# A change to a kernel

A Trainium2 kernel in raw Bass. Each change is traced through the code before it is run; then its result is given, and at the end why.

## The inputs

From the reference program:

~~~python
kernel_name = 'mk_conv_attn_hybrid_d4_conv_nchw128_r4_6cc230'
~~~

The reference program's inputs, by name, type and shape:

~~~text
x: float32 [32, 32, 16, 16]
L0_conv_g: float32 [32]
L0_conv_w_qkv: float32 [384, 32]
L0_conv_mem_kv: float32 [2, 4, 32, 4]
L0_conv_w_out: float32 [32, 128]
L0_conv_b_out: float32 [32]
L1_conv_weight_comp: float32 [32, 169]
L1_conv_kpe: float32 [1, 1, 51, 51]
L2_attn_v_matrix: float32 [4, 8, 1, 32, 32]
L2_attn_q_matrix: float32 [4, 8, 1, 32, 32]
L2_ffn_router_w: float32 [32, 8]
L2_ffn_router_b: float32 [8]
L2_ffn_expert_w: float32 [8, 32, 32]
L2_ffn_expert_b: float32 [8, 32]
L3_attn_Wq: float32 [32, 32]
L3_attn_bq: float32 [32]
L3_attn_Wk: float32 [32, 32]
L3_attn_bk: float32 [32]
L3_attn_Wv: float32 [32, 32]
L3_attn_bv: float32 [32]
L3_attn_Wu: float32 [32, 64]
L3_attn_bu: float32 [64]
L3_attn_pos_w: float32 [1023]
L3_attn_ln_gamma: float32 [64]
L3_attn_ln_beta: float32 [64]
L3_attn_Wf: float32 [64, 32]
L3_attn_bf: float32 [32]
L3_ffn_ffn_w1: float32 [33, 19, 32, 128]
L3_ffn_ffn_b1: float32 [33, 19, 128]
L3_ffn_ffn_w2: float32 [33, 19, 128, 32]
L3_ffn_ffn_b2: float32 [33, 19, 32]
L3_ffn_wq: float32 [33, 19, 32, 32]
L3_ffn_wk: float32 [33, 19, 32, 32]
L3_ffn_wv: float32 [33, 19, 32, 32]
L3_ffn_wo: float32 [33, 19, 32, 32]
L3_ffn_attn_mask: bool [33, 19]
L3_ffn_ffn_mask: bool [33, 19]
~~~

## The kernel

This version passes the check below. Parts that the changes do not touch are left out, as marked.

~~~python
import concourse.bass as bass
import numpy as np
from concourse import mybir
from contextlib import ExitStack
F32 = mybir.dt.float32
BF16 = mybir.dt.bfloat16
I32 = mybir.dt.int32
ALU = mybir.AluOpType
ACT = mybir.ActivationFunctionType
AXX = mybir.AxisListType.X
B, C, H, W = 32, 32, 16, 16
N = H * W
J, G = 4, 8
S = N // 128
COLS = G * N
CH = 512
# ... lines 17 to 21 left out
KS, CONV_P = 51, 13
R = H - 1
# ... lines 24 to 28 left out
AH, AHD = 4, 8
NB, NOPS, HID = 33, 19, 128
EARLY = 128 + 2 * 23 * W + 384 + C + MEM + 128 + MEM + 2 + CONV_P ** 2
# ... lines 32 to 36 left out
def gather_squares(pe, m, bank, sq, g, first, final):
    for q in range(QN):
        mm = pe.matmul(m.ps[32 * q:32 * q + 32, bank, 0:NQ], m.gather[:, g, :],
                       sq[:, g * N + q * NQ:g * N + (q + 1) * NQ], start=first, stop=final)
# ... lines 41 to 58 left out
    for _ in range(n):
        pe.matmul(m.ps[:, bank, :], m.ident[:, :], m.lasting[:, 0:CH], start=True, stop=True)
def token_norm(m, sem, name, parts, outs, eps, mean_w, gamma=None, ready=None):
# ... lines 62 to 71 left out
    ps = m.ps
    sq = [m.tmpA, m.tmpB]
# ... lines 74 to 123 left out
def instance_norm(nc, m, sem, name, src, dst, src_loaded, beside_sp, first_act=None, beside_pool=None, then_act=None,
# ... lines 125 to 130 left out
    with nc.Block() as block:
        @block.vector
        def _(dve):
# ... lines 134 to 143 left out
            for g in range(G):
                c = slice(g * N, (g + 1) * N)
                dve.tensor_scalar(dst[:, c], src[:, c], m.bag[:, 2 * g:2 * g + 1], m.inv8[:, g:g + 1],
# ... lines 147 to 166 left out
def linear_attention(nc, m, sem):
    ps = m.ps
# ... lines 169 to 194 left out
    turned_copied = sem("la_turned_copied")
# ... lines 196 to 217 left out
    def rows_of(j):
        return slice(32 * j, 32 * j + 32)
    def tokens(u):
        return slice(u * 128, (u + 1) * 128)
# ... lines 222 to 230 left out
    with nc.Block() as block:
        @block.tensor
        def _(pe):
# ... lines 234 to 236 left out
            for k in range(NCH):
                pe.wait_ge(squared, k + 1)
                for g in (2 * k, 2 * k + 1):
                    mm = gather_squares(pe, m, 4, m.tmpB, g, g == 0, g == G - 1)
# ... lines 241 to 290 left out
            def context(first, end):
                for bank, b0, b1 in W2_BANKS:
                    for b in range(max(first, b0), min(end, b1)):
                        g, j = divmod(b, J)
# ... lines 295 to 326 left out
            pe.wait_ge(turned_copied, 1)
# ... lines 328 to 357 left out
        def _(dve):
            own = sem("la_dve")
            dve.tensor_tensor(m.wobd[:, :].rearrange("p (h c) -> p h c", h=HEADS),
                              m.wo[:, None, :].broadcast_to([128, HEADS, C]),
                              m.blkone[:, 0:128:C].unsqueeze(2).broadcast_to([128, HEADS, C]),
                              ALU.mult).then_inc(wo_spread, 1)
            dve.tensor_reduce(m.small[:, 0:1], m.memk[:, :], AXX, ALU.max).then_inc(own, 1)
            dve.tensor_scalar(m.gs[:, :], m.gcol[:, :], float(C) ** 0.5, None, ALU.mult).then_inc(own, 1)
            dve.wait_ge(own, 2)
# ... lines 367 to 376 left out
            for k in range(NCH):
                c = slice(k * CH, (k + 1) * CH)
# ... lines 379 to 389 left out
            def subtract_maxima(u):
                dve.tensor_reduce(by_head(q_stat(m.qmax, u)), q_bank(u), AXX, ALU.max).then_inc(qmax_ready, 1)
                dve.wait_ge(qmax_ready, u + 1)
                dve.tensor_tensor(q_unit(u), q_bank(u),
                                  by_head(q_stat(m.qmax, u)).unsqueeze(3).broadcast_to([128, J, HEADS, DH]),
                                  ALU.subtract).then_inc(qsub_done, 1)
            def invert_sums(u):
                dve.wait_ge(qexp_done, u + 1)
                dve.tensor_reduce(by_head(q_stat(m.qsum, u)), q_unit(u), AXX, ALU.add).then_inc(qsum_ready, 1)
                dve.wait_ge(qsum_ready, u + 1)
                dve.reciprocal(q_stat(m.qinv, u), q_stat(m.qsum, u)).then_inc(qinv_ready, 1)
            def sum_context(n):
                bank, b0, b1 = W2_BANKS[n]
                dve.wait_ge(w2_ready, n + 1)
                dve.tensor_tensor(m.w2sum[:, b0:b1, :], ps[:, bank, 0:(b1 - b0) * 33].rearrange("p (b c) -> p b c", c=33),
                                  m.kmem[:, b0:b1, :], ALU.add).then_inc(w2_summed, 1)
            for r in range(NCH):
                dve.wait_ge(q_ready, r + 1)
                for i in range(RND):
                    subtract_maxima(RND * r + i)
                    if r == 0 and i == 0:
                        dve.wait_ge(turned, 1)
                        dve.tensor_copy(m.kmrow[:, :], ps[:, 4, 0:64].bitcast(BF16)).then_inc(turned_copied, 1)
# ... lines 413 to 428 left out
            dve.tensor_tensor(m.w2[:, :, :], m.w2sum[:, :, 0:C],
                              m.ksum[:, :, None].broadcast_to([128, B, C]), ALU.mult).then_inc(w2_scaled, 1)
            for k in range(NCH):
                c = slice(k * CH, (k + 1) * CH)
                dve.wait_ge(out_ready, k + 1)
                dve.scalar_tensor_tensor(m.x[:, c], ps[:, k, :], m.bout[:, 0:1], m.x[:, c],
                                         ALU.add, ALU.add).then_inc(added, 1)
        @block.scalar
        def _(act):
            for k in range(NCH):
                c = slice(k * CH, (k + 1) * CH)
                act.activation(m.tmpB[:, c], m.z[:, c], ACT.Square).then_inc(squared, 1)
# ... lines 441 to 444 left out
            def copy_values(u):
                i = u % RND
                act.activation(m.vtok1[u][:, :, :, 0:C],
                               ps[:, 4:8, i * 128:(i + 1) * 128].rearrange("p j (h c) -> p j h c", h=HEADS),
                               ACT.Copy).then_inc(v_copied, 1)
# ... lines 450 to 456 left out
            def copy_queries(u):
                g, s = divmod(u, S)
                act.wait_ge(qt_ready, u + 1)
                act.activation(qf[:, :, :].rearrange("p (j g) n -> p j g n", j=J)[:, :, g, s * 128:(s + 1) * 128],
                               ps[:, 7 - u % 2, :].rearrange("p (j n) -> p j n", j=J), ACT.Copy).then_inc(qt_copied, 1)
# ... lines 462 to 492 left out
        @block.sync
        def _(sp):
            sp.wait_ge(classes, CLASSES)
            sp.dma_start(m.scratch_w, m.wclass[:, :, :]).then_inc(m.classes_stored, 16)
            sp.wait_ge(m.classes_stored, 16)
            for half, dst in enumerate((m.bl, m.br)):
                for q in range(8):
                    src = bass.AP(tensor=m.scratch_w.tensor, offset=m.scratch_w.offset + (q + half) * (2 * R + 1),
                                  ap=[[1, W], [CLASSES * (2 * R + 1), C], [1, W]])
                    sp.dma_start(dst[16 * q:16 * q + 16, :, :], src).then_inc(m.loaded_classes, 16)
        @block.gpsimd
        def _(pool):
            built = sem("la_pool")
            pool.tensor_copy(m.identb[:, :], m.ident[:, :]).then_inc(built, 1)
            pool.memset(m.memvo[:, :, C:C + 1], 1.0).then_inc(built, 1)
            pool.memset(m.kparts[:, :, :], 0.0).then_inc(built, 1)
            for u in range(UN):
                last = pool.memset(m.vtok1[u][:, :, :, C:C + 1], 1.0)
            last.then_inc(ones_set, 1)
            wc = m.wcomp[:, :].rearrange("c (a b) -> c a b", a=CONV_P)
            for q, (lo, hi) in enumerate(CLASS_SPANS):
                n = hi - lo + 1
                pool.tensor_copy(m.wclass[:, :, R - hi:R - lo + 1],
                                 wc[:, CLASS0:CLASS0 + CLASSES, CLASS0 + q:CLASS0 + q + 1]
                                 .broadcast_to([C, CLASSES, n])).then_inc(classes, 1)
            km = m.kmax[:, :].rearrange("p (j g) -> p j g", j=J)
            left = m.kleft[:, :].rearrange("p (j g) -> p j g", j=J)
            part = [m.kparts[:, :, i:3 * G:3] for i in range(3)]
            pool.wait_ge(built, 3)
            pool.wait_ge(km_ready, 1)
            pool.tensor_copy(part[0], km).then_inc(parts, 1)
            pool.wait_ge(parts, 1)
            pool.tensor_tensor(left, km, part[0], ALU.subtract).then_inc(parts, 1)
            pool.wait_ge(parts, 2)
            pool.tensor_copy(part[1], left).then_inc(parts, 1)
            pool.wait_ge(parts, 3)
            pool.tensor_tensor(part[2], left, part[1], ALU.subtract).then_inc(parts, 1)
            pool.wait_ge(f_done, 1)
            pool.wait_ge(w2mem_copied, 1)
            for half in range(2):
                g = slice(half * G // 2, (half + 1) * G // 2)
                pool.tensor_tensor(m.kmem[:, half * B // 2:(half + 1) * B // 2, :].rearrange("p (g j) c -> p g j c", j=J),
                                   m.kfac[:, :].rearrange("p (j g) -> p g j", j=J)[:, g, :].unsqueeze(3)
                                   .broadcast_to([128, G // 2, J, 33]),
                                   m.w2mem[:, None, None, :].broadcast_to([128, G // 2, J, 33]),
                                   ALU.mult).then_inc(memterm, 1)
            for u in range(UN):
                pool.wait_ge(qinv_ready, u + 1)
                pool.tensor_tensor(q_unit(u), q_unit(u), by_head(q_stat(m.qinv, u)).unsqueeze(3)
                                   .broadcast_to([128, J, HEADS, DH]), ALU.mult).then_inc(qnorm_done, 1)
def peripheral_convolution(nc, m, sem, d):
    ps = m.ps
    zt = m.tmpA
    T = m.big
    yt_ready = sem("cv_zt_ready")
    yt_copied = sem("cv_zt_copied")
    t_ready = sem("cv_t_ready")
    t_copied_a = sem("cv_t_copied_a")
    t_copied_v = sem("cv_t_copied_v")
    turned = sem("cv_turned")
    turned_copied = sem("cv_turned_copied")
    made = sem("cv_made")
# ... lines 555 to 564 stand in the diff
            sp.wait_ge(turned_copied, 1)
            last = d.pos_w.shape[0] - 1
# ... lines 567 to 581 stand in the diff
                for i in range(4):
                    t = 4 * q + i
                    mm = pe.transpose(ps[:, q, i * 128:(i + 1) * 128], m.z[:, t * 128:(t + 1) * 128], m.ident[:, :])
# ... lines 585 to 616 stand in the diff
        @block.scalar
        def _(act):
            for q in range(NCH):
                act.wait_ge(yt_ready, q + 1)
# ... lines 621 to 646 stand in the diff
def linear_transformer(nc, m, sem):
    ps = m.ps
    zt = m.tmpA
    HALVES = range(2)
    GH = G // 2
    def pair(name):
        return [sem(f"lt_{name}_{hf}") for hf in HALVES]
    zt_ready = sem("lt_zt_ready")
    zt_copied = sem("lt_zt_copied")
    g_ready = pair("g_ready")
    g_masked = pair("g_masked")
    p_ready = pair("p_ready")
    p_copied = pair("p_copied")
    m_ready = pair("m_ready")
    a_made = pair("a_made")
    abd_made = pair("abd_made")
    r_ready = pair("r_ready")
    r_copied = pair("r_copied")
    wt_ready = pair("wt_ready")
    wt_copied = pair("wt_copied")
    wbd_made = pair("wbd_made")
    w_ready = pair("w_ready")
    w_copied = pair("w_copied")
    out_ready = sem("lt_out_ready")
    added = sem("lt_added")
    gbd, abd = m.gbd, m.abd
    def half(t, hf):
        return t[:, GH * hf:GH * hf + GH]
    def bank_mw(hf):
        return ps[:, 4 + 2 * hf, 0:GH * 32]
    def bank_rg(hf):
        return ps[:, 5 + 2 * hf, 0:GH * 32]
    def by_batch(t):
        return t.rearrange("p (g d) -> p g d", g=GH)
    def spread(dve, dst, src):
        return dve.tensor_tensor(dst.rearrange("p g (j c) -> p g j c", j=J),
                                 src.unsqueeze(2).broadcast_to([128, GH, J, 32]),
                                 m.blkone[:, :].rearrange("p (j c) -> p j c", j=J).unsqueeze(1)
                                 .broadcast_to([128, GH, J, 32]), ALU.mult)
    norm = token_norm(m, sem, "ln1", [m.x], [m.z], EPS_T, m.blkmean)
    with nc.Block() as block:
        @block.tensor
        def _(pe):
            norm.pe(pe)
            for q in range(NCH):
                pe.wait_ge(norm.done, max(q + 1, BANKS_FREE))
                for i in range(4):
                    t = 4 * q + i
                    mm = pe.transpose(ps[:, q, i * 128:(i + 1) * 128], m.z[:, t * 128:(t + 1) * 128], m.ident[:, :])
                mm.then_inc(zt_ready, 1)
            for g in range(G):
                if g % 2 == 0:
                    pe.wait_ge(zt_copied, g // 2 + 1)
                for s in range(S):
                    t = 2 * g + s
                    mm = pe.matmul(ps[:, 5 + 2 * (g // GH), (g % GH) * 128:(g % GH) * 128 + 128],
                                   zt[:, t * 128:(t + 1) * 128], zt[:, t * 128:(t + 1) * 128],
                                   start=(s == 0), stop=(s == S - 1))
                if g % GH == GH - 1:
                    mm.then_inc(g_ready[g // GH], 1)
            for L in range(LAYERS):
                for hf in HALVES:
# ... lines 709 to 714 left out
                for hf in HALVES:
# ... lines 716 to 718 left out
                    for h in range(ZHEADS):
                        mm = pe.matmul(bank_mw(hf), m.qbd[:, L, h, :], half(m.pmat, hf)[:, :, h * 32:(h + 1) * 32],
                                       start=(h == 0), stop=(h == ZHEADS - 1))
                    mm.then_inc(m_ready[hf], 1)
                for hf in HALVES:
                    pe.wait_ge(abd_made[hf], L + 1)
                    if L < LAYERS - 1:
                        for g in range(GH):
                            mm = pe.matmul(bank_rg(hf)[:, g * 32:(g + 1) * 32], half(gbd, hf)[:, g, :],
                                           half(m.amat, hf)[:, g, :], start=True, stop=True)
                        mm.then_inc(r_ready[hf], 1)
                    for g in range(GH):
                        mm = pe.matmul(bank_mw(hf)[:, g * 32:(g + 1) * 32], half(abd, hf)[:, g, :],
                                       half(m.wt, hf)[:, g, :], start=True, stop=True)
                    mm.then_inc(wt_ready[hf], 1)
                if L < LAYERS - 1:
                    for hf in HALVES:
                        pe.wait_ge(r_copied[hf], L + 1)
                        for g in range(GH):
                            mm = pe.matmul(bank_rg(hf)[:, g * 32:(g + 1) * 32], half(abd, hf)[:, g, :],
                                           half(m.rmat, hf)[:, g, :], start=True, stop=True)
                        mm.then_inc(g_ready[hf], 1)
            for hf in HALVES:
                pe.wait_ge(wbd_made[hf], 1)
                for g in range(GH):
                    mm = pe.transpose(ps[:, hf, g * 128:(g + 1) * 128], half(abd, hf)[:, g, :], m.ident[:, :])
# ... lines 745 to 753 left out
        def _(dve):
            norm.dve(dve)
            for hf in HALVES:
                dve.wait_ge(g_ready[hf], 1)
                dve.tensor_tensor(half(gbd, hf), by_batch(ps[:, 5 + 2 * hf, :]),
                                  m.blkone[:, None, :].broadcast_to([128, GH, 128]), ALU.mult).then_inc(g_masked[hf], 1)
            for L in range(LAYERS):
                for hf in HALVES:
# ... lines 762 to 764 left out
                    dve.scalar_tensor_tensor(half(m.amat, hf), by_batch(bank_mw(hf)), 1.0 / (N * ZHEADS),
                                             m.ident32[:, None, :].broadcast_to([128, GH, 32]),
                                             ALU.mult, ALU.add).then_inc(a_made[hf], 1)
                    dve.wait_ge(a_made[hf], L + 1)
                    spread(dve, half(abd, hf), half(m.amat, hf)).then_inc(abd_made[hf], 1)
                if L < LAYERS - 1:
                    for hf in HALVES:
                        dve.wait_ge(g_ready[hf], L + 2)
                        spread(dve, half(gbd, hf), by_batch(bank_rg(hf))).then_inc(g_masked[hf], 1)
            for hf in HALVES:
                dve.wait_ge(wt_copied[hf], LAYERS)
                spread(dve, half(abd, hf), half(m.wt, hf)).then_inc(wbd_made[hf], 1)
            for hf in HALVES:
                dve.wait_ge(w_ready[hf], 1)
                dve.tensor_copy(half(gbd, hf).rearrange("p g d -> p (g d)"), ps[:, hf, :]).then_inc(w_copied[hf], 1)
            for k in range(NCH):
                c = slice(k * CH, (k + 1) * CH)
                dve.wait_ge(out_ready, k + 1)
                dve.tensor_tensor(m.x[:, c], m.x[:, c], ps[:, (2, 3, 4, 6)[k], :], ALU.add).then_inc(added, 1)
        @block.scalar
        def _(act):
            norm.act(act)
            for q in range(NCH):
                act.wait_ge(zt_ready, q + 1)
                act.activation(zt[:, q * CH:(q + 1) * CH], ps[:, q, :], ACT.Copy).then_inc(zt_copied, 1)
            for L in range(LAYERS):
                for q in range(NCH):
                    hf = q // (NCH // 2)
                    act.wait_ge(p_ready[hf], NCH // 2 * L + q % (NCH // 2) + 1)
                    act.activation(m.pmat[:, 2 * q:2 * q + 2, :].rearrange("p g d -> p (g d)"), ps[:, q, :],
                                   ACT.Copy).then_inc(p_copied[hf], 1)
                for hf in HALVES:
                    if L < LAYERS - 1:
                        act.wait_ge(r_ready[hf], L + 1)
                        act.activation(half(m.rmat, hf), by_batch(bank_rg(hf)), ACT.Copy).then_inc(r_copied[hf], 1)
                    act.wait_ge(wt_ready[hf], L + 1)
                    act.activation(half(m.wt, hf), by_batch(bank_mw(hf)), ACT.Copy).then_inc(wt_copied[hf], 1)
def mixture_of_experts(nc, m, sem):
    ps = m.ps
    z = m.z
    NT = G * S * J
# ... lines 806 to 822 left out
    with nc.Block() as block:
# ... lines 824 to 870 left out
        def add(dve, k):
            c = slice(k * CH, (k + 1) * CH)
            dve.wait_ge(out_ready, 2 * (k + 1))
            dve.tensor_tensor(m.x[:, c], m.x[:, c], ps[:, 6 + k % 2, :], ALU.add).then_inc(added, 1)
        @block.vector
        def _(dve):
# ... lines 877 to 884 left out
            bc = [128, NT, E]
            st = m.stat
            dve.wait_ge(logits_ready, 1)
            step(dve.tensor_tensor(l, lots(ps[:, 0, :]), m.rb[:, None, :].broadcast_to(bc), ALU.add))
            step(dve.tensor_reduce(st[:, 0, :], l, AXX, ALU.max))
            rank = m.rank[:, None, :].broadcast_to(bc)
            step(dve.tensor_tensor(l, l, st[:, 0, :].unsqueeze(2).broadcast_to(bc), ALU.subtract))
            step(dve.scalar_tensor_tensor(k, l, 0.0, rank, ALU.is_ge, ALU.mult))
            step(dve.tensor_reduce(st[:, 1, :], k, AXX, ALU.max))
            step(dve.tensor_tensor(one, k, st[:, 1, :].unsqueeze(2).broadcast_to(bc), ALU.is_equal))
            step(dve.scalar_tensor_tensor(k, one, -3.0e38, l, ALU.mult, ALU.add))
            step(dve.tensor_reduce(st[:, 3, :], k, AXX, ALU.max))
            step(dve.tensor_tensor(k, k, st[:, 3, :].unsqueeze(2).broadcast_to(bc), ALU.is_ge))
            step(dve.tensor_tensor(k, k, rank, ALU.mult))
            step(dve.tensor_reduce(st[:, 1, :], k, AXX, ALU.max))
            step(dve.tensor_tensor(sel, k, st[:, 1, :].unsqueeze(2).broadcast_to(bc), ALU.is_equal))
            step(dve.tensor_tensor(sel, sel, one, ALU.add))
            dve.wait_ge(exp_done, 1)
            step(dve.tensor_tensor(sel, sel, lots(m.elg), ALU.mult))
            step(dve.tensor_reduce(st[:, 1, :], sel, AXX, ALU.add))
            step(dve.reciprocal(st[:, 2, :], st[:, 1, :]))
            step(dve.tensor_tensor(sel, sel, st[:, 2, :].unsqueeze(2).broadcast_to(bc), ALU.mult))
# ... lines 907 to 916 left out
            for w in range(NW):
# ... lines 918 to 923 left out
                if w % E == E - 1 and k >= 1:
                    add(dve, k - 1)
            add(dve, NCH - 1)
        @block.scalar
        def _(act):
# ... lines 929 to 932 left out
            for h in range(2):
                act.wait_ge(gt_ready, h + 1)
                act.activation(m.gt[:, h * 1024:(h + 1) * 1024], gt_ps[:, h * 1024:(h + 1) * 1024],
                               ACT.Copy).then_inc(gt_copied, 1)
# ... lines 937 to 939 left out
def squared_attention(nc, m, sem):
    ps = m.ps
# ... lines 942 to 944 left out
    exact = [m.tmpB, m.rstd]
# ... lines 946 to 961 left out
    order = [(g, h, jp) for g in range(G) for h in range(AH) for jp in range(2)]
    NU = len(order)
# ... lines 964 to 966 left out
    def rows_of(j):
        return slice(32 * j, 32 * j + 32)
# ... lines 969 to 971 left out
    with nc.Block() as block:
        @block.tensor
        def _(pe):
# ... lines 975 to 988 left out
            def scores(u0):
                g, h, _ = order[u0]
# ... lines 991 to 997 left out
                for s in range(S):
                    at = g * N + s * 128
                    for u in (u0, u0 + 1):
                        for k in range(2):
                            rows = rows_of(2 * order[u][2] + k)
# ... lines 1003 to 1011 left out
            def values(u0):
                g, h, _ = order[u0]
# ... lines 1014 to 1021 left out
                for s in range(S):
                    at = 0 if s == 0 else N
                    for k in range(2):
                        for u in (u0, u0 + 1):
                            j = 2 * order[u][2] + k
# ... lines 1027 to 1037 left out
        def _(dve):
            norm.dve(dve)
            def mask_queries(k, h):
                if h == 0:
                    dve.wait_ge(silu_done, k + 1)
                c = slice(k * CH, (k + 1) * CH)
# ... lines 1044 to 1051 left out
            for k in range(NCH):
                dve.wait_ge(v_ready, k + 1)
                dve.tensor_tensor(vtok[:, k * CH:(k + 1) * CH].rearrange("p (a d) -> p a d", d=32),
                                  ps[:, NCH + k, :].rearrange("p (a d) -> p a d", d=32),
                                  m.bv[:, None, :].broadcast_to([128, 16, 32]), ALU.add).then_inc(v_biased, 1)
            for u in range(NU):
# ... lines 1058 to 1060 left out
                dve.tensor_tensor(diagonal(u),
                                  ps[:, 2 * (u % 3):2 * (u % 3) + 2, :]
                                  .rearrange("p k (d n) -> p k d n", n=128)[:, :, 0:3:2, :],
                                  m.causal[:, None, None, :].broadcast_to([128, 2, 2, 128]),
# ... lines 1065 to 1073 left out
        def _(act):
            norm.act(act)
            for x in range(2):
                for k in range(NCH):
                    c = slice(k * CH, (k + 1) * CH)
# ... lines 1079 to 1081 left out
            def silu_values(k):
                c = slice(k * CH, (k + 1) * CH)
# ... lines 1084 to 1091 left out
            def spread_values(first, end):
                act.wait_ge(v_done, end)
                t = slice(4 * J * first, 4 * J * end)
                for h in range(AH):
                    c = slice(AHD * h, AHD * (h + 1))
                    act.activation(vm[:, t, h, c], vtok[:, first * CH:end * CH].rearrange("p (t d) -> p t d", d=32)[:, :, c],
                                   ACT.Copy).then_inc(v_spread, 1)
# ... lines 1099 to 1126 left out
    last_norm = token_norm(m, sem, "ln4", [m.x], [m.h], EPS_T, m.blkmean,
                           ready=lambda eng, k: eng.wait_ge(summed, NCH + k + 1))
    with nc.Block() as block:
        @block.tensor
        def _(pe):
            norm.pe(pe)
            for w, (i, _) in enumerate(both):
# ... lines 1134 to 1137 left out
            for k in range(NCH):
                pe.wait_ge(gated, NCH + k + 1)
                for i, part in enumerate((m.sa, m.pa)):
# ... lines 1141 to 1145 left out
        def _(dve):
            norm.dve(dve)
            for w, (i, part) in enumerate(both):
                for k in range(NCH):
                    c = slice(k * CH, (k + 1) * CH)
                    dve.wait_ge(norm.shifted, 2 * k + i + 1)
                    dve.wait_ge(u_ready, NCH * w + k + 1)
                    dve.scalar_tensor_tensor(part[:, c], ps[:, 4 * w + k, :], m.bu[:, i:i + 1], part[:, c],
                                             ALU.add, ALU.mult).then_inc(gated, 1)
            for k in range(NCH):
                c = slice(k * CH, (k + 1) * CH)
                dve.tensor_tensor(m.x[:, c], m.x[:, c], z[:, c], ALU.add).then_inc(summed, 1)
            for k in range(NCH):
                c = slice(k * CH, (k + 1) * CH)
                dve.wait_ge(relu_done, k + 1)
                dve.wait_ge(summed, k + 1)
                dve.tensor_tensor(m.x[:, c], m.x[:, c], m.tmpB[:, c], ALU.add).then_inc(summed, 1)
            last_norm.dve(dve)
        @block.scalar
        def _(act):
            norm.act(act)
            for k in range(NCH):
                act.wait_ge(f_ready, k + 1)
                act.activation(m.tmpB[:, k * CH:(k + 1) * CH], ps[:, k, :], ACT.Relu,
                               bias=m.bf[:, 0:1]).then_inc(relu_done, 1)
            last_norm.act(act)
def next_codes(dve, m, made, prod, n=0):
# ... lines 1173 to 1177 left out
    dve.scalar_tensor_tensor(m.nextcode[:, :], m.revop[:, :], float(SPAN), m.nextcode[:, :],
                             ALU.mult, ALU.add).then_inc(made, 1)
    dve.wait_ge(made, n + 3)
    return n + 3
def routed_blocks(nc, m, sem):
    ps = m.ps
    h = m.h
    m_ps = ps[:, 7, 0:N // 2].bitcast(BF16)
    ut, vtok = m.tmpA, m.tmpB
# ... lines 1187 to 1201 left out
    def rows_of(j):
        return slice(32 * j, 32 * j + 32)
# ... lines 1204 to 1207 left out
    def state(eng, name, regs, p):
        eng.wait_ge(go[name], 1)
        eng.reg_load(regs, m.state[0:1, 4 * p:4 * p + 3])
        eng.sem_clear(go[name])
    def running(eng, regs):
        return eng.snap(regs[0]) < NB
    def in_turns(eng, regs, body, turns=2):
        def others(i):
            with eng.If(running(eng, regs)):
# ... lines 1217 to 1219 left out
            with eng.Else():
                eng.nop()
        with eng.While(lambda: running(eng, regs)):
            body(0)
            others(1)
    def registers(eng, name):
        return [eng.alloc_register(f"{name}_{r}") for r in ("step", "op", "code")]
    with nc.Block() as block:
        @block.sync
        def _(sp):
            regs = registers(sp, "sp")
            sp.dma_start(m.atab[:, :], m.d_atab).then_inc(tables, 16)
            def body(p):
# ... lines 1233 to 1237 left out
                with sp.If(sp.snap(regs[2]) > 1):
                    sp.dma_start(m.wsm[p].rearrange("d k (j c) -> d k j c", j=J),
                                 row(m.d_small)[0].rearrange("d (k c) -> d k c", k=4)[:, :, None, :]
                                 .broadcast_to([C, 4, J, C])).then_inc(sg["matrices"], 16)
                with sp.Else():
                    sp.nop()
                sp.dma_start(m.w1[p], row(m.d_w1).broadcast_to([J, C, HID])).then_inc(sg["up_loaded"], 16)
                sp.dma_start(m.b1[:, p:p + 1], row(m.d_b1)[0]).then_inc(sg["loaded"], 16)
                sp.dma_start(m.w2f[p], row(m.d_w2)[0]).then_inc(sg["loaded"], 16)
                sp.dma_start(m.b2[:, p:p + 1], row(m.d_b2).broadcast_to([J, C, 1])).then_inc(sg["loaded"], 16)
# ... lines 1248 to 1251 left out
        def _(pe):
            regs = registers(pe, "pe")
            def body(p):
                sg, old = sets[p], sets[1 - p]
                def scores(g, j, half):
                    cols = slice(g * N, (g + 1) * N)
                    at = g * N + half * 128
                    return pe.matmul(ps[:, j, half * N:(half + 1) * N], ut[rows_of(j), at:at + 128], h[rows_of(j), cols],
                                     start=True, stop=True)
                def shift(g, j):
                    return pe.matmul(ps[:, 4 + j % 2, :].rearrange("p (t n) -> p t n", t=S), m.sel[rows_of(j), g, :],
                                     m.mrow[rows_of(j), g % 2, None, :].broadcast_to([32, S, N]),
# ... lines 1264 to 1268 left out
                def pair_scores(g, h_):
                    for half in range(S):
                        for j in pair(h_):
                            mm = scores(g, j, half)
# ... lines 1273 to 1324 left out
                def attention():
                    pe.wait_ge(sg["matrices"], 16)
                    for i, (a, b) in enumerate(((0, 1), (2, 3))):
# ... lines 1328 to 1368 left out
                def feed_forward():
                    pe.wait_ge(sg["up_loaded"], 16)
                    def up(w):
                        k, j = divmod(w, J)
                        rows = slice(32 * j, 32 * j + 32)
# ... lines 1374 to 1418 left out
        def _(act):
            regs = registers(act, "act")
            def body(p):
                sg = sets[p]
                def attention():
                    for k, bank in enumerate((4, 5, 7, 6)):
                        act.wait_ge(sg["u_ready"], k + 1)
                        act.activation(ut[:, k * CH:(k + 1) * CH], ps[:, bank, :], ACT.Copy).then_inc(sg["u_copied"], 1)
                    def copy_values(k, bank):
                        act.wait_ge(sg["vt_ready"], k + 1)
                        act.activation(vtok[:, k * CH:(k + 1) * CH], ps[:, bank, :], ACT.Copy).then_inc(sg["vt_copied"], 1)
                    copy_values(0, 4)
                    copy_values(1, 5)
                    def keep(g):
                        act.wait_ge(sg["pv_ready"], g + 1)
                        act.activation(m.yz[:, g, :], ps[:, 6, :], ACT.Copy).then_inc(sg["y_kept"], 1)
# ... lines 1435 to 1518 left out
        def _(dve):
            regs = registers(dve, "dve")
            def choose(p, again=True):
# ... lines 1522 to 1532 left out
                step(dve.tensor_scalar(m.packed[:, :], sc[:, 1:2], -1.0, float((TOP + 1) * SPAN - 1),
                                       ALU.mult, ALU.add))
# ... lines 1535 to 1545 left out
                dve.tensor_scalar(m.lim[:, :], st[:, 0:1], -128.0, float(SPAN - 1 - 128), ALU.mult,
                                  ALU.add).then_inc(ctl, 1)
# ... lines 1548 to 1552 left out
            def body(p):
# ... lines 1554 to 1586 left out
                def feed_forward():
                    dve.wait_ge(sg["loaded"], 16 * NLOAD)
                    for k in range(NCH):
                        for j in (1, 3):
# ... lines 1591 to 1594 left out
                            dve.tensor_scalar(m.z1[:, w % 8, :], ps[:, w % 6, :], m.b1[:, p:p + 1], 0.0, ALU.add,
# ... lines 1596 to 1609 left out
                    state(dve, "dve", regs, 1 - p)
                dve.sem_inc(sg["through"], 1)
            dve.sem_inc(sets[1]["through"], 1)
            choose(0, again=False)
            state(dve, "dve", regs, 0)
            in_turns(dve, regs, body)
    with nc.Block() as block:
        @block.vector
        def _(dve):
            for k in range(NCH):
                c = slice(k * CH, (k + 1) * CH)
                dve.tensor_tensor(m.x[:, c], m.x[:, c], h[:, c], ALU.add).then_inc(added, 1)
        @block.sync
        def _(sp):
            stored = sem("rb_stored")
            for k in range(NCH):
                sp.wait_ge(added, k + 1)
                sp.dma_start(m.d_out.rearrange("(g j) c n -> (j c) g n", j=J)[:, 2 * k:2 * k + 2, :],
                             m.x[:, k * CH:(k + 1) * CH].rearrange("p (g n) -> p g n", g=2)).then_inc(stored, 16)
            sp.wait_ge(stored, 16 * NCH)
def place(nc, m, ctx):
    def sb(name, shape, dt=F32):
        return ctx.enter_context(nc.sbuf_tensor(name, shape, dt))
    m.ps = ctx.enter_context(nc.psum_tensor("ps", [128, 8, CH], F32))
    R_ = sb("R", [128, 4 * B * N])
    P_ = sb("P", [128, 2 * COLS])
    Q_ = sb("Q", [128, 2 * COLS])
    m.x = sb("x", [128, COLS])
    m.z = sb("z", [128, COLS])
    m.tmpA = sb("tmpA", [128, COLS])
    m.tmpB, m.rstd = Q_[:, 0:COLS], Q_[:, COLS:2 * COLS]
    def view(at, names, dims, dt=F32, base=R_):
        size = 1
        for d in dims:
            size *= d
        t = base[:, at:at + (size // 2 if dt == BF16 else size)]
        if dt != F32:
            t = t.bitcast(dt)
        if len(dims) == 1:
            return t
        letters = "abcde"[:len(dims)]
        kw = {letters[i]: dims[i] for i in range(1, len(dims))}
        return t.rearrange(f"p ({' '.join(letters)}) -> p {' '.join(letters)}", **kw)
    r = B * N
    m.r0, m.r1, m.r2, m.r3 = (view(i * r, "", [B, N]) for i in range(4))
    m.ek = view(r, "", [G * S, J, 128])
    m.qtok = view(3 * r, "", [G * S, J, 128])
    m.vtok1 = [view(2 * r + u * 528, "", [J, HEADS, 33]) for u in range(G * S - 1)] + [
        view(1536, "", [J, HEADS, 33], base=P_)]
    m.lsel = view(1024, "", [G, 128], BF16, base=P_)
    m.lsel32 = view(1024, "", [G * 64], base=P_)
    at = 2064
    m.kparts = view(at, "", [J, 32], BF16, base=P_); at += 64
    m.kleft = view(at, "", [B], base=P_); at += B
    m.kmrow = view(at, "", [128], BF16, base=P_); at += 64
    m.wobd = view(at, "", [128], base=P_); at += 128
    m.wvo = view(at, "", [128], base=P_); at += 128
    m.memvo = view(at, "", [HEADS, 33], base=P_)[0:MEM]; at += HEADS * 33
    m.kem = view(at, "", [MEM], base=P_); at += MEM
    m.kemt = view(at, "", [128], base=P_)[0:MEM]; at += 128
    m.w2mem = view(at, "", [33], base=P_); at += 33
# ... lines 1671 to 1677 stand in the diff
    m.qbd = view(at, "", [LAYERS, ZHEADS, 128]); at += LAYERS * ZHEADS * 128
    m.vt4 = view(at, "", [LAYERS * ZHEADS * 32]); at += LAYERS * ZHEADS * 32
    m.gbd = view(at, "", [G, 128]); at += G * 128
    m.abd = view(at, "", [G, 128]); at += G * 128
    m.pmat = view(at, "", [G, ZHEADS * 32]); at += G * ZHEADS * 32
    m.amat = view(at, "", [G, 32]); at += G * 32
    m.wt = view(at, "", [G, 32]); at += G * 32
    m.rmat = view(at, "", [G, 32]); at += G * 32
    at = 3 * r + COLS + 1024
    m.ew4 = view(at, "", [E // 4, C])
    m.zrep = view(r, "", [J, COLS])
    m.sele = view(3 * r + 4608 + COLS, "", [E, 128], BF16)
    at = 0
    nl = G * S * J * E
    m.lg = view(at, "", [nl]); at += nl
    m.elg = view(at, "", [nl]); at += nl
    m.key = view(at, "", [nl]); at += nl
    m.one1 = view(at, "", [nl]); at += nl
    m.sel2 = view(at, "", [nl]); at += nl
    m.gparts = view(at, "", [G * S, 4, 32], BF16); at += G * S * 64
    m.stat = view(at, "", [4, G * S * J]); at += 4 * G * S * J
    m.gt = view(at, "", [COLS], BF16); at += COLS // 2
    m.gz = view(2 * r, "", [8, CH])
    m.vm = view(2 * r, "", [G * S * J, AH, 32])
    m.qm = view(0, "", [AH, COLS])
    m.att = view(3 * r, "", [8, 2, 3 * 128])
    m.sapa = view(r, "", [2, COLS])
    m.sa, m.pa = m.sapa[:, 0, :], m.sapa[:, 1, :]
    m.h = view(0, "", [COLS])
    m.et = view(2 * r, "", [2, J, S * N])
    m.yz = view(2 * r + 4096, "", [G, 2 * N])
    m.atab = view(3 * r, "", [512])
    m.sel = view(3 * r, "", [G, 128], BF16)
    m.parts = view(3 * r + 1792, "", [2, S, J, 32], BF16)
    m.mrow = view(3 * r + 2048, "", [2, N], BF16)
    m.mx = view(3 * r + 2304, "", [G, J * S])
    m.left = view(3 * r + 2368, "", [S, J])
    m.z1 = view(2 * r - 8 * CH, "", [8, CH])
    def packed(t, dims_of):
        out, at = [], 0
        for dims in dims_of:
            out.append(view(at, "", dims, base=t))
            at += int(np.prod(dims))
        assert at == t.shape[1]
        return out
    m.early = sb("early", [128, EARLY])
    (m.exchange, m.ol, m.orr, m.wqkv, m.wo, m.memk, m.wvt, m.memvt, m.gcol, m.bout, wcomp) = packed(
        m.early, [[128], [23 * W], [23 * W], [384], [C], [MEM], [128], [MEM], [1], [1], [CONV_P * CONV_P]])
    m.wcomp = wcomp[0:C]
    m.lasting = sb("lasting", [128, LASTING])
    (m.ident, m.blkone, m.causal, m.headmask, m.ident32, m.rank, m.jmask, m.rb, m.ebrep, m.bv, m.gam,
     m.bet, m.bu, m.bf, m.bqk, m.wqkbd, m.wvbd, m.rwbd, m.wubd, m.wfbd, revop, revstep, m.hcol) = packed(
        m.lasting, [[128], [128], [128], [AH, 32], [32], [E], [J], [E], [C], [C], [2], [2], [2], [1], [2],
                    [2, 128], [128], [J * E], [2, 128], [2, 128], [NOPS], [NB + 1], [AH]])
    m.revop, m.revstep = revop[0:1], revstep[0:1]
    m.gather = sb("gather", [128, G, B])
    m.scatter = sb("scatter", [128, G, 128])
    m.identb = sb("identb", [128, 128], BF16)
    m.blkmean = sb("blkmean", [128, 128])
    m.blkmean64 = sb("blkmean64", [128, 128])
    m.sele32 = view(3 * r + 7168, "", [E, 128])
# ... lines 1739 to 1751 left out
    m.wclass = view(COLS + 512, "", [CLASSES, 2 * R + 1], base=Q_)[0:C]
    m.bl = view(3072, "", [C, W], base=P_)
    m.br = view(3072 + CH, "", [C, W], base=P_)
    m.bparts = (view(0, "", [3, CH], BF16, base=P_), view(3 * r + 3200, "", [3, CH], BF16))
    m.onehot = (view(3 * r + 3200 + 768, "", [23 * W], BF16), view(3 * r + 3200 + 768 + 192, "", [23 * W], BF16))
    m.kmat = view(2 * CH, "", [S, N], base=P_)
# ... lines 1758 to 1784 left out
def toeplitz_rows(tensor_ap, first, row_step, dims):
    return bass.AP(tensor=tensor_ap.tensor, offset=tensor_ap.offset + first, ap=[[row_step, dims[0]]] + dims[1])
def load_first(nc, m, sem, d):
    x_loaded = [sem(f"ld_x_loaded_{k}") for k in range(NCH)]
    set_up = sem("ld_set_up")
    def start_sp(sp):
# ... lines 1791 to 1794 left out
        for s in range(S):
            for y in range(H // S):
                first = KS // 2 - R
                src = toeplitz_rows(d.kpe, (first + y + (S - 1 - s) * (H // S)) * KS + first, 1,
                                    (W, [[KS, H], [1, W]]))
                sp.dma_start(m.kmat_rev[16 * y:16 * y + 16, s, :].rearrange("p (y x) -> p y x", y=H),
# ... lines 1801 to 1815 left out
def load_second(nc, m, sem, d):
    def start(sp):
# ... lines 1818 to 1821 left out
        sp.wait_ge(m.loaded_kpe, 16 * S * (H // S))
# ... lines 1823 to 1825 left out
    def first_parts(act):
        for s, t in enumerate((m.ol, m.orr)):
            act.activation(m.onehot[s][:, :], t[:, :], ACT.Copy).then_inc(cast, 1)
        act.wait_ge(m.loaded_classes, 16 * 16)
        for s in range(2):
            act.activation(m.bparts[s][:, 0, :], rest[s], ACT.Copy).then_inc(cast, 1)
    def second_parts(act):
        for s in range(2):
            act.wait_ge(left, s + 1)
            act.activation(m.bparts[s][:, 1, :], rest[s], ACT.Copy).then_inc(cast, 1)
    def leave(pool):
        pool.wait_ge(m.loaded_classes, 16 * 16)
        for s in range(2):
            pool.wait_ge(cast, s + 3)
            pool.tensor_tensor(rest[s], rest[s], m.bparts[s][:, 0, :], ALU.subtract).then_inc(left, 1)
        for s in range(2):
            pool.wait_ge(cast, s + 5)
            pool.tensor_tensor(m.bparts[s][:, 2, :], rest[s], m.bparts[s][:, 1, :], ALU.subtract).then_inc(left, 1)
    instance_norm(nc, m, sem, "gn1", m.x, m.z, None, start, first_parts, leave, second_parts,
                  lambda pe: keep_busy(pe, m, 7, 8))
def prepare(dve, m, made):
# ... lines 1847 to 1855 left out
    for i in range(3):
        step(dve.tensor_copy(m.ebpart[:, i, :], m.ebrep[:, :]))
        step(dve.tensor_tensor(m.ebrep[:, :], m.ebrep[:, :], m.ebpart[:, i, :], ALU.subtract))
        step(dve.tensor_tensor(m.ebbd[:, i, :].rearrange("p (j c) -> p j c", j=J),
                               m.ebpart[:, i, None, :].broadcast_to([128, J, C]),
                               m.jmask[:, :, None].broadcast_to([128, J, C]), ALU.mult))
    step(dve.tensor_copy(m.sele[:, :, :], m.sele32[:, :, :]))
    step(dve.tensor_copy(m.wt[:, :, :], m.ident32[:, None, :].broadcast_to([128, G, 32])))
# ... lines 1864 to 1868 left out
    step(dve.scalar_tensor_tensor(cd, m.maskf[:, :], 3.0, cd, ALU.mult, ALU.add))
    step(dve.scalar_tensor_tensor(cd, m.maskaf[:, :], -2.0, cd, ALU.mult, ALU.add))
    bc = [1, NB + 1, NOPS]
    base = m.base[:, :, :]
    step(dve.tensor_scalar(m.ro[:, :], m.revop[:, :], 4.0, float(SPAN - 1 - TOP * 4 - TOP * 128), ALU.mult, ALU.add))
    step(dve.tensor_scalar(m.rs[:, :], m.revstep[:, :], 128.0, None, ALU.mult))
    step(dve.tensor_tensor(base, m.rs[:, :].unsqueeze(2).broadcast_to(bc), m.ro[:, None, :].broadcast_to(bc), ALU.add))
# ... lines 1876 to 1878 left out
def conv_attn_hybrid(nc, d):
    m = Mem()
    with ExitStack() as ctx:
        def stages(*runs, last=False):
            sems = []
            with ExitStack() as own:
                def sem(name):
                    sems.append(own.enter_context(nc.semaphore(name)))
                    return sems[-1]
# ... lines 1888 to 1908 left out
        m.scratch_w = nc.dram_tensor("scratch_w", [C, CLASSES, 2 * R + 1], F32, kind="Internal").ap()
        m.scratch_x = nc.dram_tensor("scratch_x", [B, C, N], F32, kind="Internal").ap()
# ... lines 1911 to 1921 left out
def constants():
# ... lines 1923 to 1925 left out
    out = {"ident": np.eye(128, dtype=f),
# ... lines 1927 to 1930 left out
           "rank": np.broadcast_to(np.arange(E, 0, -1), (128, E)).astype(f),
# ... lines 1932 to 1941 left out
    own = (p[:, None] // C == b[None, :] % J)[:, None, :] & (b[None, None, :] // J == np.arange(G)[None, :, None])
    out["gather"] = own.astype(f)
    out["scatter"] = np.tile(own.transpose(2, 1, 0), (QN, 1, 1)).astype(f)
    out["headmask"] = np.broadcast_to(np.arange(32)[None, :] // AHD == np.arange(AH)[:, None],
# ... lines 1946 to 1950 left out
    for name, first, lo in (("ol", 0, -R), ("orr", 1, -R + 8)):
        t = np.zeros((8, 16, 23, 16), f)
        for q in range(8):
            a, b = CLASS_SPANS[first + q]
# ... lines 1955 to 1958 left out
def kernel(**inputs):
# ... lines 1960 to 1978 left out
    early = [c["exchange"], c["ol"], c["orr"], tile(a["L0_conv_w_qkv"].T), a["L0_conv_w_out"].T,
# ... lines 1980 to 1983 left out
    lasting = [c["ident"], c["blkone"], c["causal"], c["headmask"].reshape(128, -1), c["ident32"], c["rank"],
               c["jmask"], rows(a["L2_ffn_router_b"]), np.tile(eb, (128 // E, 1)), rows(a["L3_attn_bv"]),
               tile(a["L3_attn_ln_gamma"].reshape(2, C).T), tile(a["L3_attn_ln_beta"].reshape(2, C).T),
               tile(a["L3_attn_bu"].reshape(2, C).T), tile(a["L3_attn_bf"].reshape(C, 1)),
# ... lines 1988 to 2020 left out
    return r.results[0]["out_0"].reshape(B, C, H, W)
~~~

## The check

Each version is built for the chip and then run in the instruction-level simulator with its race detector on. The run must end, and the outputs must be finite and agree with the reference within bounds. A version can fail by a data race, a semaphore race, a deadlock, NaN or inf, wrong values, a read of memory that it has not written, or a refusal by the build. The simulator fills memory that was never written with NaN and refuses most reads of bytes that still belong to an earlier tile.

## Change 1, to the kernel above

~~~diff
--- before.py
+++ after.py
@@ -555,10 +555,26 @@
     rel_loaded = sem("cv_rel_loaded")
     out_ready = sem("cv_out_ready")
     out_copied = sem("cv_out_copied")
-    out_stored = sem("cv_out_stored")
+    out_stored = [sem(f"cv_out_stored_{h}") for h in range(2)]
     out_loaded = sem("cv_out_loaded")
     added = sem("cv_added")
-    NT = H * S
+    HR = H // S
+    NT = H + HR
+    order = [(t, by_act) for i in range(HR) for t, by_act in ((i, False), (HR + i, True), (H + i, False))]
+    made_by = [[n for n, (_, by_act) in enumerate(order) if by_act == who] for who in (True, False)]
+    def source(t):
+        return (1, t) if t < HR else (0, t - HR)
+    def wait_tile(eng, n):
+        who = 0 if order[n][1] else 1
+        eng.wait_ge((t_copied_a, t_copied_v)[who], made_by[who].index(n) + 1)
+    def store(eng, h, cc):
+        dst = m.scratch_x.rearrange("b (ci cc) n -> cc b ci n", cc=4)[cc]
+        eng.dma_start(dst[:, 4 * h:4 * h + 4, :], m.co[32 * cc:32 * cc + 32, 4 * h:4 * h + 4, :])\
+            .then_inc(out_stored[h], 16)
+    def reload(eng, h, j):
+        eng.dma_start(m.tmpB[32 * j + 16 * h:32 * j + 16 * h + 16, :].rearrange("p (g n) -> p g n", g=G),
+                      m.scratch_x.rearrange("(g j) c n -> j c g n", j=J)[j][16 * h:16 * h + 16])\
+            .then_inc(out_loaded, 16)
     with nc.Block() as block:
         @block.sync
         def _(sp):
@@ -567,15 +583,18 @@
             for s in range(S):
                 sp.dma_start(m.relt[:, s, :], toeplitz_rows(d.pos_w, last - (N - 1) - 128 * s - 127, 1,
                                                             (128, [[1, N]]))).then_inc(rel_loaded, 16)
-            for h in range(2):
-                sp.wait_ge(out_copied, 4 * (h + 1))
-                for cc in range(4):
-                    dst = m.scratch_x.rearrange("b (ci cc) n -> cc b ci n", cc=4)[cc]
-                    sp.dma_start(dst[:, 4 * h:4 * h + 4, :], m.co[32 * cc:32 * cc + 32, 4 * h:4 * h + 4, :])\
-                        .then_inc(out_stored, 16)
-            sp.wait_ge(out_stored, 8 * 16)
-            sp.dma_start(m.tmpB[:, :].rearrange("p (g n) -> p g n", g=G),
-                         m.scratch_x.rearrange("(g j) c n -> (j c) g n", j=J)).then_inc(out_loaded, 16)
+            sp.wait_ge(out_copied, 4)
+            for cc in range(4):
+                store(sp, 0, cc)
+            sp.wait_ge(out_stored[0], 4 * 16)
+            for j in range(J):
+                reload(sp, 0, j)
+            sp.wait_ge(out_copied, 8)
+            for cc in range(2):
+                store(sp, 1, cc)
+            sp.wait_ge(out_stored[1], 4 * 16)
+            for j in range(2):
+                reload(sp, 1, j)
         @block.tensor
         def _(pe):
             for q in range(NCH):
@@ -585,32 +604,36 @@
                 mm.then_inc(yt_ready, 1)
             pe.matmul(ps[:, 4, :], m.exchange[:, :], m.kmat_rev[:, :, :].rearrange("p s n -> p (s n)"),
                       start=True, stop=True).then_inc(turned, 1)
-            for w in range(NT):
-                y, s = divmod(w, S)
+            for w, (t, _) in enumerate(order):
+                half, y = source(t)
                 if w < 4:
                     pe.wait_ge(yt_copied, w + 1)
                 else:
-                    pe.wait_ge(t_copied_a if w % 2 == 0 else t_copied_v, (w - 4) // 2 + 1)
+                    wait_tile(pe, w - 4)
                 for i in range(3):
-                    mm = pe.matmul(ps[:, w % 4, :], m.onehot[s][:, (R - y) * W:(R - y + 8) * W], m.bparts[s][:, i, :],
+                    mm = pe.matmul(ps[:, w % 4, :], m.onehot[half][:, (R - y) * W:(R - y + 8) * W], m.bparts[half][:, i, :],
                                    start=(i == 0), stop=(i == 2))
                 mm.then_inc(t_ready, 1)
-            pe.wait_ge(t_copied_a, NT // 2)
-            pe.wait_ge(t_copied_v, NT // 2)
+            for n in range(NT - 4, NT):
+                wait_tile(pe, n)
             pe.wait_ge(rel_loaded, 16 * S)
             pe.matmul(ps[:, 5, :], m.exchange[:, :], m.relt[:, :, :].rearrange("p s n -> p (s n)"),
                       start=True, stop=True).then_inc(turned, 1)
             for ci in range(C // 4):
                 if ci == 1:
                     pe.wait_ge(turned_copied, 2)
-                for cc in range(4):
-                    c = 4 * ci + cc
-                    o = ps[32 * cc:32 * cc + 32, (4 + ci) % 8, 0:N]
-                    for s in range(S):
-                        lhsT = zt[:, s * G * 128 + c:(s + 1) * G * 128:C]
-                        rhs = T[:, s, :, :].rearrange("p y (c x) -> p y c x", c=C)[:, :, c, :]
-                        pe.matmul(o, lhsT, rhs, start=(s == 0), stop=False)
-                        mm = pe.matmul(o, lhsT, m.kmat[:, s, :], start=False, stop=(s == S - 1))
+                for step, half in (("own", 0), ("shared", 0), ("shared", 1), ("own", 1)):
+                    for cc in range(4):
+                        c = 4 * ci + cc
+                        o = ps[32 * cc:32 * cc + 32, (4 + ci) % 8, 0:N]
+                        lhsT = zt[:, half * G * 128 + c:(half + 1) * G * 128:C]
+                        if step == "own":
+                            first = HR * (1 - half)
+                            rhs = T[:, first:first + H, :].rearrange("p y (c x) -> p y c x", c=C)[:, :, c, :]
+                            mm = pe.matmul(o, lhsT, rhs, start=(half == 0), stop=(half == 1))
+                        else:
+                            cols = slice(half * HR * W, (half + 1) * HR * W)
+                            pe.matmul(o[:, cols], lhsT, m.kmat[:, half, cols], start=False, stop=False)
                 mm.then_inc(out_ready, 1)
             pe.wait_ge(out_copied, 1)
             keep_busy(pe, m, 4, 11)
@@ -621,26 +644,36 @@
                 act.activation(zt[:, :].rearrange("p (s g x) -> p g s x", s=S, g=G)[:, 2 * q:2 * q + 2],
                                ps[:, q, :].rearrange("p (g s x) -> p g s x", g=2, s=S),
                                ACT.Copy).then_inc(yt_copied, 1)
-            for w in range(0, NT, 2):
-                y, s = divmod(w, S)
+            for w in made_by[0]:
                 act.wait_ge(t_ready, w + 1)
-                act.activation(T[:, s, y, :], ps[:, w % 4, :], ACT.Copy).then_inc(t_copied_a, 1)
+                act.activation(T[:, order[w][0], :], ps[:, w % 4, :], ACT.Copy).then_inc(t_copied_a, 1)
             for ci in range(C // 4):
                 act.wait_ge(out_ready, ci + 1)
                 act.activation(m.co[:, ci, :], ps[:, (4 + ci) % 8, 0:N],
                                ACT.Copy).then_inc(out_copied, 1)
+            act.wait_ge(out_copied, 8)
+            for cc in range(2, 4):
+                store(act, 1, cc)
+            act.wait_ge(out_stored[1], 4 * 16)
+            for j in range(2, J):
+                reload(act, 1, j)
         @block.vector
         def _(dve):
             dve.wait_ge(turned, 1)
             dve.tensor_copy(m.kmat[:, :, :].rearrange("p s n -> p (s n)"), ps[:, 4, :]).then_inc(turned_copied, 1)
-            for w in range(1, NT, 2):
-                y, s = divmod(w, S)
+            dve.wait_ge(turned_copied, 1)
+            for w in made_by[1]:
+                t = order[w][0]
+                half, y = source(t)
                 dve.wait_ge(t_ready, w + 1)
-                dve.tensor_copy(T[:, s, y, :], ps[:, w % 4, :]).then_inc(t_copied_v, 1)
+                dve.tensor_tensor(T[:, t, :].rearrange("p (c x) -> p c x", c=C),
+                                  ps[:, w % 4, :].rearrange("p (c x) -> p c x", c=C),
+                                  m.kmat[:, half, None, y * W:(y + 1) * W].broadcast_to([128, C, W]),
+                                  ALU.add).then_inc(t_copied_v, 1)
             dve.wait_ge(turned, 2)
             dve.tensor_copy(m.relt[:, :, :].rearrange("p s n -> p (s n)"), ps[:, 5, :]).then_inc(turned_copied, 1)
             prepare(dve, m, made)
-            dve.wait_ge(out_loaded, 16)
+            dve.wait_ge(out_loaded, 8 * 16)
             for k in range(NCH):
                 c = slice(k * CH, (k + 1) * CH)
                 dve.tensor_tensor(m.x[:, c], m.x[:, c], m.tmpB[:, c], ALU.add).then_inc(added, 1)
@@ -1671,7 +1704,7 @@
     m.kfac = view(at, "", [B], base=P_); at += B
     m.kmem = view(0, "", [B, 33], base=Q_)
     m.w2sum = view(B * 33, "", [B, 33], base=Q_)
-    m.big = view(0, "", [S, H, CH])
+    m.big = view(0, "", [H + H // S, CH])
     m.co = view(3 * r + 4608, "", [C // 4, N])
     at = 2 * r
     m.qv = view(at, "", [LAYERS * ZHEADS * (128 + 32)])
~~~

### Trace

**1. The diff, hunk by hunk.**
- Setup: `out_stored` becomes two semaphores. `NT` becomes 24. New names are `HR`, `order`, `made_by`, `source`, `wait_tile`, `store` and `reload`.
- SP: stores and reloads go by channel half. `tmpB` is now filled by 16-partition DMAs.
- PE tiles: 24 tiles in banks 0–3, with `onehot[half]` and `bparts[half]`. The drain waits on the last four tiles.
- PE output: per `ci`, four steps across the four quadrants of bank `(4+ci)%8`. `kmat` covers 128 columns only.
- ACT: copies the tiles in `made_by[0]`, then issues two stores and two reloads.
- DVE: waits on its own `kmat` copy, then makes its tiles as PSUM plus `kmat`. It waits for `out_loaded` at 128.
- `place`: `m.big` goes from [2,16,512] to [24,512].

**2. Does one tile serve both halves?** `ol` has `lo` = -R and `orr` has -R + 8, and the columns start at `(R - y) * W`. For source row yi the displacement is yi - y in half 0 and yi + 8 - y in half 1. With t = y in half 1 and t = y + 8 in half 0, both equal yi + 8 - t.

`bl` and `br` differ by one class through `(q + half) * (2 * R + 1)`, matching `first` 0 and 1, so the weights agree where both halves cover a displacement. The shared tiles t = 8..15 need -7..7. Half 0 spans -15..7, which contains that. `source(8)` = (0,0), `source(7)` = (1,7), `source(23)` = (0,15).

For the reads, `first = HR * (1 - half)` gives T[8:24] for half 0, which is y = 0..15, and T[0:16] for half 1, also y = 0..15. The unified index is right.

**3. Is the kpe term added exactly once?** DVE makes t = 0..7 and t = 16..23. At t = 3 it adds `kmat[:, 1, 48:64]`, and at t = 20 (half 0, y = 12) `kmat[:, 0, 192:208]`. Each of these tiles is read by one half only: 0..7 by half 1, 16..23 by half 0.

ACT makes 8..15 with no addition. They are rows 0..7 of half 0 and rows 8..15 of half 1. The "shared" steps add `kmat[:, 0, 0:128]` to columns 0:128 and `kmat[:, 1, 128:256]` to columns 128:256. Every half and row therefore gets the term once, with its own `kmat` slice, so `kmat` itself need not be shift invariant here.

**4. Accumulation flags.** For ci = 0, bank 4, the order is own half 0 with start for cc 0..3, then shared 0, shared 1 and own half 1. Could one cc's start clear another's bits? Outputs sit at `32 * cc`, and `lhsT` has 1024/32 = 32 columns, so each covers exactly one quadrant. The Trainium skill's PSUM page gives the zero region as bank times the written quadrants, so the four groups are independent. Own half 0 sets all 256 columns before any shared matmul, and the later ones add. The last `mm` is own half 1 at cc = 3. The TensorE page says matmuls complete in program order, so `out_ready` covers all sixteen.

**5. Tile handshake.** In `order`, n % 3 == 1 is ACT. `made_by[0]` = 1,4,…,22 (8 entries) and `made_by[1]` = 0,2,3,5,…,23 (16).
- PE at w = 4 waits tile 0: `t_copied_v` 1. At w = 5, tile 1: `t_copied_a` 1. At w = 6, tile 2: v 2. At w = 12, tile 8: index 5 in v, so v 6. At w = 23, tile 19: a 7.
- The reused bank is w % 4 = (w-4) % 4, exactly the tile waited for.
- Final waits are tiles 20..23: v 14, v 15, a 8, v 16, so every tile is copied before the outputs.

Each counter has one incrementing engine that works in tile order. PE never runs more than four tiles ahead, and DVE's first wait, `turned` 1, is met before the tile loop, so no cycle forms.

**6. Is `kmat` ready for its readers?** DVE issues `tensor_copy(m.kmat…)` with `turned_copied` and then waits for 1 itself; the second increment comes only after all its tiles. PE reads `kmat` after `t_copied_v` 16, which follows that wait. The bank 4 overwrite by ci = 0 is ordered by the same chain. Could the `relt` load, issued after `turned_copied` 1, destroy `kmat`? The `relt` placement is left out. The old PE read `kmat` in every output group after it had waited for `rel_loaded`, so a passing kernel keeps those bytes apart.

**7. Operand legality.** The DVE `tensor_tensor` has one PSUM input, one SBUF input starting at partition 0, and an fp32 SBUF output. The shapes are [128,32,16] throughout. The `None` index followed by `broadcast_to` turns [128,1,16] into that shape. `m.kmat` occupies P_ 1024..1535; `bparts[0]` ends at 768. ACT and DVE read different banks at a time, and PE writes a third, so each bank has one user between semaphores.

**8. Stores and reloads.** `c = 4*ci + cc`; `store` with h = 0 covers ci 0..3 for one cc, so four stores write c 0..15. `reload(h, j)` takes c 16h..16h+15 into partitions 32j+16h onward, shape [16,8,256] on both sides. SP issues four stores and waits `out_stored[0]` 64, all that semaphore ever gets. For half 1, SP issues cc 0,1 and ACT cc 2,3; both wait 64 on `out_stored[1]`, also its total, so no partial sum of increments can meet it. The DMA page asks for the completion semaphore between dependent DMAs, which these waits provide.

ACT waits `out_copied` 8 before its own stores, so its copies into `co` have finished. SP's half 0 stores read ci 0..3, while ACT still writes ci 4..7: disjoint bytes. Half 0 reloads run beside half 1 stores on disjoint channels of `scratch_x`.

`out_loaded` receives 4 + 2 from SP and 2 from ACT: 8 × 16 = 128, the DVE wait. Neither queue waits on something behind the other's wait.

**9. Does an earlier reload hit a live `tmpB`?** `tmpB` is Q_[0:2048]. The printed users in this stage are the reload and DVE's final add; `wclass` starts at 2560. `prepare` is partly left out, but it was unordered with the old reload as well: both followed `turned_copied` 2 with nothing between them. The new half 0 reload also follows `out_copied` 4, hence ci = 1 and `turned_copied` 2. No new overlap is visible.

**10. Placement.** `m.big` shrinks to 12288 words inside its former 16384, so no new bytes are taken. `co` at 3r + 4608 and the `bparts[1]` region are untouched. One more semaphore is used in a stage; the total per stage cannot be formed, but the growth is one.

**11. Weighing.** Nothing printed fails. The riskiest new access is DVE's read of `kmat` while making tiles, closed by `dve.wait_ge(turned_copied, 1)`. Next is the split reload, closed by `sp.wait_ge(out_stored[1], 4 * 16)` and its twin on ACT. The remaining doubt is the unseen placement and `prepare` lines. The forecast is a pass.

Verdict before the run: it passes the check (chance of passing: 88 in 100).

### Result

The version passed the check. It also gave the right result on a Trainium2 chip.

## Why change 1 passed

A near version failed with a semaphore race:

~~~text
SemaphoreRace: Activation (I-1762) increments semaphore 179:cv_out_stored from 80 to 96 and is not ordered after SP (I-1447)'s wait for it >= 64, which can be met by SP (I-1442) (incremented it to 16), SP (I-1443) (incremented it to 32), SP (I-1444) (incremented it to 48), SP (I-1445) (incremented it to 64) and also by SP (I-1443) (incremented it to 32), SP (I-1444) (incremented it to 48), SP (I-1445) (incremented it to 64) and this update: on hardware the wait may pass after either.
~~~

From that version to this one:

~~~diff
--- before.py
+++ after.py
@@ -556,5 +556,5 @@
     out_ready = sem("cv_out_ready")
     out_copied = sem("cv_out_copied")
-    out_stored = sem("cv_out_stored")
+    out_stored = [sem(f"cv_out_stored_{h}") for h in range(2)]
     out_loaded = sem("cv_out_loaded")
     added = sem("cv_added")
@@ -571,5 +571,5 @@
         dst = m.scratch_x.rearrange("b (ci cc) n -> cc b ci n", cc=4)[cc]
         eng.dma_start(dst[:, 4 * h:4 * h + 4, :], m.co[32 * cc:32 * cc + 32, 4 * h:4 * h + 4, :])\
-            .then_inc(out_stored, 16)
+            .then_inc(out_stored[h], 16)
     def reload(eng, h, j):
         eng.dma_start(m.tmpB[32 * j + 16 * h:32 * j + 16 * h + 16, :].rearrange("p (g n) -> p g n", g=G),
@@ -587,5 +587,5 @@
             for cc in range(4):
                 store(sp, 0, cc)
-            sp.wait_ge(out_stored, 4 * 16)
+            sp.wait_ge(out_stored[0], 4 * 16)
             for j in range(J):
                 reload(sp, 0, j)
@@ -593,5 +593,5 @@
             for cc in range(2):
                 store(sp, 1, cc)
-            sp.wait_ge(out_stored, 8 * 16)
+            sp.wait_ge(out_stored[1], 4 * 16)
             for j in range(2):
                 reload(sp, 1, j)
@@ -655,5 +655,5 @@
             for cc in range(2, 4):
                 store(act, 1, cc)
-            act.wait_ge(out_stored, 8 * 16)
+            act.wait_ge(out_stored[1], 4 * 16)
             for j in range(2, J):
                 reload(act, 1, j)
~~~

The place most easily broken is the store-to-reload handover through `scratch_x`, because half 1's stores are now split between two issuing engines. SP may reload half 0 only once its own four stores have landed. ACT's stores are ordered after `act.wait_ge(out_copied, 8)`, not after SP's wait.

With a single `out_stored`, the near version's SP wait for 64 could be met by three of SP's stores plus one ACT store. The message names exactly this: Activation's increment from 80 to 96 stands in for SP I-1442's. SP would then reload half 0 while one of its stores was still in flight.

`out_stored = [sem(f"cv_out_stored_{h}") for h in range(2)]` and `.then_inc(out_stored[h], 16)` prevent it. Each semaphore receives only four increments of 16, and each wait asks for 64, its whole total, so no subset of increments can meet a wait.

The deciding rule, that a wait must not be satisfiable by a different set of increments, is in the message. The DMA page agrees: two DMAs in flight sharing a semaphore can fill each other's count. In the version before change 1 SP issued every store and waited once, for all `8 * 16`.

The trace in hindsight. Step 8 decided it: it counts 64 on each of `out_stored[0]` and `out_stored[1]` as the whole total and concludes that no partial sum of increments can meet the wait; the near version's message shows the fault that arises when the two halves share one semaphore. Recounted, `out_loaded` gets 4 + 2 + 2 DMAs, 128 in all, and the tile waits in step 5 (v 14, v 15, a 8, v 16) hold. Steps 6, 9 and 10 leaned on left-out lines: the placement of `relt`, the body of `prepare` and the stage's total of semaphores. The pass settles those doubts for the simulator, and the separate chip run gave the right result.

To carry over. When DMAs feeding one semaphore are split over two issuing engines, check that each wait asks for the total of all increments that can arrive by then; a wait below that total needs its own semaphore or an ordering of the later increments.
